# A change to a kernel

A Trainium2 kernel in raw Bass. Each change is traced through the code before it is run; then its result is given, and at the end why.

## The inputs

From the reference program:

~~~python
kernel_name = 'mk_conv_preact_d2_conv_nchw128_4916a9'
~~~

The reference program's inputs, by name, type and shape:

~~~text
x: float32 [8, 128, 256, 256]
L0_conv_w_c1: float32 [128, 512]
L0_conv_b_c1: float32 [128]
L0_conv_bn1_g: float32 [128]
L0_conv_bn1_b: float32 [128]
L0_conv_dw_w: float32 [128, 1, 3, 3]
L0_conv_dw_b: float32 [128]
L0_conv_gn_g: float32 [128]
L0_conv_gn_b: float32 [128]
L0_conv_pw1_w: float32 [128, 128]
L0_conv_pw1_b: float32 [128]
L0_conv_pw2_w: float32 [128, 128]
L0_conv_pw2_b: float32 [128]
L0_conv_w_c2: float32 [512, 128]
L0_conv_b_c2: float32 [512]
L0_conv_bn2_g: float32 [512]
L0_conv_bn2_b: float32 [512]
L1_conv_kernel: float32 [4, 4]
~~~

## The kernel

This version passes the check below. Parts that the changes do not touch are left out, as marked.

~~~python
import numpy as np
import concourse.bass as bass
from concourse import mybir
from contextlib import ExitStack
F32 = mybir.dt.float32
F32R = mybir.dt.float32r
BF16 = mybir.dt.bfloat16
ALU = mybir.AluOpType
ACT = mybir.ActivationFunctionType
AX = mybir.AxisListType
B, C, H, W = 8, 128, 256, 256
HW = H * W
H2, W2 = H // 2, W // 2
HW2 = H2 * W2
GRP = 4
NG = C // GRP
EPS = 1e-5
BANK = 512
TAPS = 9
BN_W = 6
# ... lines 21 to 30 left out
K_QM = K_M48 + 48
# ... lines 32 to 53 left out
    def __init__(self, engine, semaphore, base=0):
        self.engine, self.semaphore, self.base, self.n = engine, semaphore, base, 0
    def link(self, instruction):
        self.n += 1
        instruction.then_inc(self.semaphore, 1)
        self.engine.wait_ge(self.semaphore, self.base + self.n)
def build(nc, x, vec, wc1, pw1, pw2, wc2, kern, halo_k, const, out):
    z_d = nc.dram_tensor("z_scratch", (C, B, HW2), F32, kind="Internal").ap()
    u_d = nc.dram_tensor("u_scratch", (C, B, HW2), F32, kind="Internal").ap()
    y_d = nc.dram_tensor("y_scratch", (B, C, H, W), F32, kind="Internal").ap()
    with ExitStack() as keep:
# ... lines 65 to 67 left out
        KR = sbk("blur_taps", [128, 16])
        neg_half = sbk("neg_half", [128, NG])
        x_gmean = sbk("x_group_mean", [128, B])
        x_cmean = sbk("x_channel_mean", [128, B])
        z_sum = sbk("z_sum", [128, B * CH1])
        z_sq = sbk("z_sq", [128, B * CH1])
        sem = lambda name: keep.enter_context(nc.semaphore(name))
        keepers = dict(sem=sem, V=V, KR=KR, neg_half=neg_half,
                       x_gmean=x_gmean, x_cmean=x_cmean, z_sum=z_sum, z_sq=z_sq)
        phase_conv1(nc, keepers, x, vec, wc1, kern, halo_k, const, z_d)
        K = sbk("constants", [128, K_ALL])
        n128 = sbk("mean_over_channels", [128, 128])
        gram = sbk("gram", [128, C + 1])
        bands = [sbk(name, [rows, 4, cols], F32R) for name, rows, cols in (
            ("band_hi", 128, 128), ("band_lo", 128, 128), ("seam_band_hi", 96, 48), ("seam_band_lo", 96, 48))]
        keepers.update(K=K, n128=n128, gram=gram, bands=bands)
# ... lines 84 to 89 left out
        nm_b = sbk("neg_mean_all", [128, B * NG])
        rs_b = sbk("rstd_all", [128, B * NG])
        keepers.update(quarter=quarter, bn2_a=bn2_a, bn2_d=bn2_d, ll_sum=ll_sum, y_sq=y_sq, nm_b=nm_b, rs_b=rs_b)
        phase_tail(nc, keepers, wc2, x, u_d, y_d, out)
ROWS1 = 8
CH1 = H // ROWS1
RES = 20
STR = 4
# ... lines 98 to 104 stand in the diff
    seen = {}
    out = []
    for kind in order:
        out.append((kind, seen.get(kind, 0)))
# ... lines 109 to 120 left out
def phase_conv1(nc, kp, x, vec, wc1, kern, halo_k, const, z_d):
    V = kp["V"]
    CW = ROWS1 * W
    ZW = CW // 4
    with ExitStack() as ctx:
        sb = lambda name, shape, dt=F32: ctx.enter_context(nc.sbuf_tensor(name, shape, dt))
        ps = lambda name, shape: ctx.enter_context(nc.psum_tensor(name, shape, F32))
        sem = kp["sem"]
        home = sb("x_resident", [128, RES, CW])
        flow = sb("x_stream", [128, STR, CW])
        stats = sb("x_stats", [128, CH1 * CW // BANK, BN_W])
        g4 = sb("group_average", [128, C])
        w_ph = sb("w_phase", [128, 4, C])
        w_f = sb("w_folded", [128, 4, C])
# ... lines 135 to 141 stand in the diff
        rs = sb("x_rstd", [128, 1])
        negb = sb("group_mean_now", [128, 1])
        bias = sb("z_bias", [128, 1])
        zp = [ps(f"z_psum{i}", [128, ZW]) for i in range(ZP)]
        small = ps("small1", [128, 4])
        s_const = sem("const_loaded")
        s_set = sem("memsets_done")
        s_prep = sem("phase_weights_done")
        s_home = [sem(f"x_resident_loaded{i}") for i in range(RES)]
        s_flow = [sem(f"x_stream_loaded{i}") for i in range(STR)]
# ... lines 152 to 158 stand in the diff
        s_fold = sem("weights_folded")
        s_bmm = sem("bias_product_ready")
        s_bias = sem("bias_ready")
        s_evac = sem("z_evacuated")
# ... lines 163 to 167 left out
        def wait_loaded(engine, b, kind, i, last):
# ... lines 169 to 171 left out
            if last:
# ... lines 173 to 179 left out
        def _(sp):
            for dst, src in ((g4[:], const[:, K_G4:K_G4 + C]), (V[:], vec), (w_sub, wc1), (kp["KR"][:], kern)):
                sp.dma_start(dst, src).then_inc(s_const, 16)
            def fetch(b, kind, i, slot):
                dst, done = (home[:, i, :], s_home[i]) if kind == "a" else (flow[:, slot, :], s_flow[slot])
                c0 = chunk_of(kind, i) * CW
                sp.dma_start(dst, xv[bass.ds(b, 1), :, c0:c0 + CW].rearrange("b c n -> c (b n)")).then_inc(done, 16)
            def wait_taken(b, less, kind, i):
                if kind == "s":
                    sp.wait_ge(s_stat, b * CH1 - less * CH1 + COUNT_AT[(kind, i)] + 1)
                else:
                    sp.wait_ge(s_conv, b * CH1 - less * CH1 + CONV_AT[(kind, i)] + 1)
# ... lines 192 to 226 left out
        def _(pool):
            pool.memset(kp["neg_half"][:], -0.5).then_inc(s_set, 1)
            pool.wait_ge(s_set, 1)
            with pool.Fori(0, B) as b:
                pool.wait_ge(s_ve, b + 1)
                nc.gpsimd.tensor_tensor(rs[:], ve[:], kp["neg_half"][:, 0:1], ALU.pow).then_inc(s_rs, 1)
        @block.vector
        def _(dve):
            dve.wait_ge(s_const, 16 * 4)
            pair = w_sub.rearrange("p (a b) o -> p a b o", b=2)
            nc.vector.tensor_tensor(t_ab[:, 0:2, :], pair[:, :, 0, :], pair[:, :, 1, :], ALU.add).then_inc(s_prep, 1)
            nc.vector.tensor_tensor(t_ab[:, 2:4, :], pair[:, :, 0, :], pair[:, :, 1, :], ALU.subtract).then_inc(s_prep, 1)
            dve.wait_ge(s_prep, 2)
            tp = t_ab.rearrange("p (a b) o -> p a b o", b=2)
            wp = w_ph[:].rearrange("p (a b) o -> p a b o", b=2)
            nc.vector.tensor_tensor(wp[:, :, 0, :], tp[:, :, 0, :], tp[:, :, 1, :], ALU.add).then_inc(s_prep, 1)
# ... lines 243 to 249 stand in the diff
                    dve.wait_ge(s_flow[i % STR], (i // STR + 1) * 16)
                else:
                    wait_loaded(dve, b, kind, i, False)
                at = i if kind == "a" else STREAM_AT[(kind, i)] % STR
                at = i % STR if kind == "s" and prologue else at
                for k in range(CW // BANK):
# ... lines 256 to 301 stand in the diff
                    at = i if kind == "a" else (i if last else STREAM_AT[(kind, i)]) % STR
                    chunk = (home if kind == "a" else flow)[:, at, :]
                    px = chunk.rearrange("c (i a j e) -> c a e i j", a=2, e=2, j=W2)
                    for half in range(ZW // BANK):
                        rows = slice(half * 4, half * 4 + 4)
                        for p in range(4):
                            ins = nc.tensor.matmul(zp[q % ZP][:, half * BANK:(half + 1) * BANK],
# ... lines 309 to 314 stand in the diff
        @block.scalar
        def _(act):
            act.sem_inc(s_sq, ZP)
            for i in range(ZT):
                act.sem_inc(s_zst[i], 16)
            with act.Fori(0, B) as b:
                act.wait_ge(s_bias, b + 1)
                for q, (kind, i) in enumerate(CONVS):
                    act.wait_ge(s_conv, b * CH1 + q + 1)
                    act.wait_ge(s_zst[q % ZT], b * 16 * (CH1 // ZT) + 16 * (q // ZT + 1))
                    nc.scalar.activation(zt[:, q % ZT, :], zp[q % ZP][:], ACT.Identity, bias=bias[:],
                                         accum_out=kp["z_sum"][:, bass.ds(b * CH1 + q, 1)]).then_inc(s_evac, 1)
                    act.wait_ge(s_evac, b * CH1 + q + 1)
                    nc.scalar.activation(zp[q % ZP][:], zp[q % ZP][:], ACT.Square, bias=bias[:],
                                         accum_out=kp["z_sq"][:, bass.ds(b * CH1 + q, 1)]).then_inc(s_sq, 1)
                    chunk = chunk_of(kind, i)
                    act.dma_start(zv[bass.ds(b, 1), :, chunk * ZW:(chunk + 1) * ZW].rearrange("b c n -> c (b n)"),
                                  zt[:, q % ZT, :]).then_inc(s_zst[q % ZT], 16)
            for i in range(ZT):
                act.wait_ge(s_zst[i], 16 + 16 * B * CH1 // ZT)
# ... lines 335 to 340 left out
PR_SLOTS = 6
# ... lines 342 to 358 left out
ACT_BEFORE = [0]
# ... lines 360 to 365 left out
def phase_mix(nc, kp, pw1, pw2, const, z_d, u_d):
    K, V, n128, neg_half = kp["K"], kp["V"], kp["n128"], kp["neg_half"]
    gram = kp["gram"]
    with ExitStack() as ctx:
        sb = lambda name, shape, dt=F32: ctx.enter_context(nc.sbuf_tensor(name, shape, dt))
        ps = lambda name, shape: ctx.enter_context(nc.psum_tensor(name, shape, F32))
        sem = kp["sem"]
# ... lines 373 to 381 left out
        u_t = sb("u_tile", [128, 4, BANK])
        u_tr = sb("u_transposed", [128, 2, 4, C + 1])
        bst = kp["z_sum"][:, 0:STEPS * BN_W].rearrange("p (a b) -> p a b", b=BN_W)
        mv = sb("o_mean_var", [128, 2])
        waiter = sb("waiter2", [128, 1])
# ... lines 387 to 389 left out
        KR = kp["KR"]
# ... lines 391 to 397 left out
        small = ps("small2", [128, 4])
# ... lines 399 to 423 left out
        s_u = sem("u_ready")
# ... lines 425 to 430 left out
        uv = u_d.rearrange("c b n -> b c n")
# ... lines 432 to 453 left out
        def _(sp):
            sp.dma_start(K[:, 0:C], const[:, 0:C]).then_inc(s_id, 16)
            def load(e):
                if e >= Z_SLOTS:
                    sp.wait_ge(s_h, e - Z_SLOTS + 1)
                b, j = divmod(e, STEPS)
                sp.dma_start(z_in[:, e % Z_SLOTS, :], zv[b, :, j * BANK:(j + 1) * BANK]).then_inc(s_z[e % Z_SLOTS], 16)
            def store(l):
                sp.wait_ge(s_u, l + 1)
                b, j = divmod(l, STEPS)
                sp.dma_start(uv[b, :, j * BANK:(j + 1) * BANK], u_t[:, l % 4, :]).then_inc(s_ust[l % 4], 16)
            for p in range(-AHEAD, ALL2 + LEAVE):
                if p + AHEAD < ALL2:
                    load(p + AHEAD)
                if p == 0:
                    sp.dma_start(w1[:], pw1).then_inc(s_w, 16)
                    sp.dma_start(w2[:], pw2).then_inc(s_w, 16)
                    sp.dma_start(K[:, C:], const[:, C:]).then_inc(s_w, 16)
                if p >= LEAVE:
                    store(p - LEAVE)
            sp.wait_ge(s_w, 48)
            for i in range(4):
                sp.wait_ge(s_ust[i], 16 * ALL2 // 4)
        @block.gpsimd
        def _(pool):
            pool.memset(plane[:, 0:1, :], 0.0).then_inc(s_zero, 1)
            pool.memset(plane[:, 1:4 * BLOCKS + 2, 0:W2 + 2:W2 + 1], 0.0).then_inc(s_zero, 1)
            pool.memset(u_tr[:, :, :, C:C + 1], 1.0).then_inc(s_zero, 1)
            pool.memset(n128[:], 1.0 / C).then_inc(s_zero, 1)
            def gap(b):
                at = b * (STEPS + 1) + STEPS
                last = freed_by(at)
                if last is not None:
                    pool.wait_ge(s_u, last + 1)
# ... lines 488 to 493 left out
            for e in range(ALL2 + 1):
# ... lines 495 to 502 left out
                first = products[:, ACT_BEFORE[e] % PR_SLOTS, :]
# ... lines 504 to 514 left out
        def _(dve):
# ... lines 516 to 535 left out
            def residual(l):
                dve.wait_ge(s_p2, l + 1)
                if l >= 4:
                    dve.wait_ge(s_ust[l % 4], 16 * (l // 4))
                    dve.wait_ge(s_tr, l - 3)
                nc.vector.scalar_tensor_tensor(
                    u_t[:, l % 4, :].rearrange("p (r c) -> p r c", c=W2),
                    p2_p[:].rearrange("p (r c) -> p r c", c=W2), V[:, V_PW2B:V_PW2B + 1],
                    rows_of(l), ALU.add, ALU.add).then_inc(s_u, 1)
            def depthwise(e):
# ... lines 546 to 549 left out
                on_pe, on_dve, _ = split_of(e)
# ... lines 551 to 567 left out
            def norm_variance(b):
# ... lines 569 to 572 left out
                nc.vector.tensor_scalar(t[:, 2:3], t[:, 5:6], -1.0, EPS, ALU.mult, ALU.add).then_inc(s_pow, 1)
                ln.link(nc.vector.tensor_tensor(t[:, 8:9], V[:, V_DWB:V_DWB + 1], t[:, 4:5], ALU.subtract))
            def norm_fold(b):
# ... lines 576 to 578 left out
                nc.vector.scalar_tensor_tensor(t[:, 7:8], t[:, 8:9], t[:, 6:7], V[:, V_GNB:V_GNB + 1],
                                               ALU.mult, ALU.add).then_inc(s_ln, 1)
            def norm_bias(b):
                dve.wait_ge(s_lnb, b + 1)
                nc.vector.tensor_tensor(b1[:, b % 2:b % 2 + 1], small[:, 2:3], V[:, V_PW1B:V_PW1B + 1],
                                        ALU.add).then_inc(s_b1, 1)
            def add_gram(b):
                dve.wait_ge(s_gm, (b + 1) * STEPS)
                nc.vector.tensor_tensor(gram[:], gram[:], g_p[:, 0:C + 1], ALU.add).then_inc(s_gacc, 1)
# ... lines 588 to 629 left out
        def _(pe):
            pe.wait_ge(s_bn1, 1 + PE_MOST)
            pe.wait_ge(s_zero, 4)
            def taps_step(e):
# ... lines 634 to 636 left out
                count = split_of(e)[0]
                for k in range(count):
                    ins = nc.tensor.matmul(dw_p[e % 2][:], diag[:, k, :], tap(k, e),
                                           start=(k == 0), stop=(k == count - 1))
                ins.then_inc(s_dw, 1)
            def pw2_step(l):
                pe.wait_ge(s_g1, l + 1)
                if l >= 1:
                    pe.wait_ge(s_u, l)
# ... lines 646 to 653 left out
            def transpose_step(l):
                pe.wait_ge(s_u, l + 1)
                if l >= 2:
                    pe.wait_ge(s_ut, l - 1)
                for q in range(4):
                    ins = nc.tensor.transpose(tr_p[l % 2][:, q * C:(q + 1) * C],
                                              u_t[:, l % 4, q * C:(q + 1) * C], K[:, K_ID:K_ID + C])
                ins.then_inc(s_tr, 1)
            def gram_step(l):
# ... lines 663 to 666 left out
                for q in range(4):
                    ins = nc.tensor.matmul(g_p[:, 0:C + 1], u_tr[:, l % 2, q, 0:C], u_tr[:, l % 2, q, :],
                                           start=(j == 0 and q == 0), stop=(j == STEPS - 1 and q == 3))
                ins.then_inc(s_gm, 1)
            for p in range(LAG_DW, ALL2 + LEAVE + LAG_GRAM):
# ... lines 672 to 679 left out
                if j == LAG_STATS and 1 <= b <= B:
                    pe.wait_ge(s_lnm, b)
                    nc.tensor.matmul(small[:, 0:2], n128[:], t[:, 0:2], start=True, stop=True).then_inc(s_lna, 1)
                if j == LAG_STATS + 1 and 1 <= b <= B:
                    pe.wait_ge(s_ln, b)
                    nc.tensor.matmul(small[:, 2:3], w1[:], t[:, 7:8], start=True, stop=True).then_inc(s_lnb, 1)
# ... lines 686 to 692 left out
        def _(act):
            act.wait_ge(s_bn1, 1)
            act.wait_ge(s_zero, 2)
            def gelu_first(e):
                act.wait_ge(s_z[e % Z_SLOTS], 16 * (e // Z_SLOTS + 1))
                at = block_of(e)
                last = freed_by(at)
                if last is not None:
                    act.wait_ge(s_u, last + 1)
# ... lines 702 to 747 left out
UNITS = H // ROWS3
UW = ROWS3 * W // 4
XW = ROWS3 * W
XS = 4
US = 4
YS = 8
KS = 4
AHEAD3 = 2
# ... lines 756 to 763 stand in the diff
LINKS_GN = 7
FIRST, SECOND, MIDDLE, DRAIN, END = range(5)
def group_at(b, phase, k, lag):
    if phase == FIRST or (phase == SECOND and k < lag) or (phase == END and k >= lag):
        return None
    return b * NG - NG + (k - lag)
def phase_tail(nc, kp, wc2, x, u_d, y_d, out):
    K, V, neg_half, gram, quarter = kp["K"], kp["V"], kp["neg_half"], kp["gram"], kp["quarter"]
    bn2_a, bn2_d, ll_sum, y_sq = kp["bn2_a"], kp["bn2_d"], kp["ll_sum"], kp["y_sq"]
    x_gmean, x_cmean, KR = kp["x_gmean"], kp["x_cmean"], kp["KR"]
    nm_b, rs_b = kp["nm_b"], kp["rs_b"]
    with ExitStack() as ctx:
        sb = lambda name, shape, dt=F32: ctx.enter_context(nc.sbuf_tensor(name, shape, dt))
        ps = lambda name, shape: ctx.enter_context(nc.psum_tensor(name, shape, F32))
        sem = kp["sem"]
# ... lines 779 to 785 left out
        x_t = sb("x_tile", [128, XS, XW])
        u_t = sb("u_in", [128, US, UW])
        g_t = sb("gelu2_out", [128, 2, 2, UW])
        sums_t = sb("pair_sums", [128, 4, UW])
        d_t = sb("quad_sums", [128, XW])
        prod = d_t[:, 0:4 * C]
        junk = sb("junk3", [128, XW], BF16)
        band_hi, band_lo, sband_hi, sband_lo = kp["bands"]
        y_t = sb("y_tile", [128, YS, 2, GRP, W])
        y_hi = sb("y_hi", [128, 2, 2 * GRP, PADW], F32R)
        y_c = sb("y_centred_tile", [128, 2 * GRP, W])
        y_lo = sb("y_lo", [128, 2, 2 * GRP, PADW], F32R)
# ... lines 798 to 802 left out
        nm_s = sb("seam_neg_mean", [96, B * NQ])
        rs_s = sb("seam_rstd", [48, B * NQ])
        st = sb("gn2_columns", [128, 10])
        spread = sb("gn2_spread", [128, 2, NG])
# ... lines 807 to 812 stand in the diff
        s_w = sem("conv2_weights_loaded")
        s_set = sem("memsets_done3")
        s_lk = sem("vector_link3")
        s_v = sem("vector_result3")
# ... lines 817 to 819 left out
        s_ready = sem("rests_counted")
        s_x = [sem(f"x_in{i}") for i in range(XS)]
        s_u = [sem(f"u_in_loaded{i}") for i in range(US)]
        s_mm = sem("conv2_band_done")
# ... lines 824 to 829 stand in the diff
        s_whole = sem("y_of_batch_stored")
        s_ga = sem("gn2_columns_ready")
        s_gp = sem("gn2_product_ready")
# ... lines 833 to 837 left out
        s_in = [sem(f"y_loaded{i}") for i in range(YS)]
# ... lines 839 to 842 left out
        s_ev = sem("blur_half_taken")
        s_st = [sem(f"out_stored{i}") for i in range(YS)]
# ... lines 845 to 851 left out
        xv = x.rearrange("b c h w -> b c (h w)")
        uv = u_d.rearrange("c b n -> b c n")
        yv = y_d.rearrange("b c h w -> b c (h w)")
# ... lines 855 to 860 stand in the diff
            with engine.Fori(2, B) as b:
                body(b, MIDDLE)
            body(B, DRAIN)
            body(B + 1, END)
        @block.sync
        def _(sp):
# ... lines 867 to 875 stand in the diff
                             ).then_inc(s_x[k % XS], 16)
            def load_group(b, k):
                g = k - LAG_LOAD
                n = group_at(b, MIDDLE, k, LAG_LOAD)
                if g == 0:
                    for i in range(XS):
                        sp.wait_ge(s_yst[i], b * (16 * UNITS // XS) + 16)
                    sp.sem_inc(s_whole, 1)
                slot = g % YS
                sp.wait_ge(s_st[slot], b * (32 * NG // YS) - 32 * NG // YS + 32 * (g // YS) + 32)
                for t in range(2):
                    sp.dma_start(y_t[:, slot, t], yr[bass.ds(n * GRP, GRP), t * 128:(t + 1) * 128, :].rearrange(
                        "c p w -> p c w")).then_inc(s_in[slot], 16)
                if g % QUAD == 0:
                    q = g // QUAD
                    sp.wait_ge(s_sc, b * NQ - NQ + q + 1)
# ... lines 892 to 904 stand in the diff
                n = group_at(b, MIDDLE, k - QUAD + 1, LAG_SEAM)
                sp.wait_ge(s_sev, b * NQ - NQ + q + 1)
                for i in range(q * QUAD, q * QUAD + QUAD):
                    sp.wait_ge(s_st[i % YS], b * (32 * NG // YS) - 32 * NG // YS + 32 * (i // YS) + 64)
                sp.dma_start(ov[bass.ds(n * GRP, 16), 127:130, :], keep_t[:, q % KS, :]).then_inc(s_sst[q % KS], 16)
            def body(b, phase):
                for k in range(LAG_SEAM if phase == END else UNITS):
                    if phase <= MIDDLE:
# ... lines 913 to 920 stand in the diff
            for i in range(YS):
                sp.wait_ge(s_st[i], 32 + 32 * B * NG // YS)
            for i in range(KS):
                sp.wait_ge(s_sst[i], 16 + 16 * B * NQ // KS)
        @block.gpsimd
        def _(pool):
            for y in (y_hi, y_lo):
                for cols in (slice(0, 2), slice(2 + W, PADW)):
                    pool.memset(y[:, :, :, cols].bitcast(F32), 0.0).then_inc(s_set, 1)
            pool.memset(quarter[:], 1.0 / GRP).then_inc(s_set, 1)
            for y in (seam_hi, seam_lo):
                for cols in (slice(0, 2), slice(2 + W, PADW)):
                    pool.memset(y[:, cols].bitcast(F32), 0.0).then_inc(s_set, 1)
            pool.wait_ge(s_v, 5)
            nc.gpsimd.tensor_tensor(t4[:, 2, :], t4[:, 1, :], neg_half[:, 0:4], ALU.pow).then_inc(s_rs, 1)
            def rests(b, phase, k):
                g = k - LAG_SPLIT
                h = g % 2
                at = b * NG - NG + g
# ... lines 940 to 943 left out
                for t in range(2):
                    part = slice(t * GRP, (t + 1) * GRP)
                    nc.gpsimd.tensor_tensor(
                        y_lo[:, h, part, 2:2 + W], y_c[:, part, :],
                        y_hi[:, h, part, 2:2 + W].bitcast(F32), ALU.subtract).then_inc(s_lo, 1)
                if g % QUAD == 2:
                    pool.wait_ge(s_sc, b * NQ - NQ + g // QUAD + 3)
                    nc.gpsimd.tensor_tensor(seam_lo[:, 2:2 + W], seam_c[:],
# ... lines 952 to 957 stand in the diff
                        pool.wait_ge(s_gve, b)
                        nc.gpsimd.tensor_tensor(st[:, 8:9], st[:, 7:8], neg_half[:, 0:1], ALU.pow).then_inc(s_grs, 1)
            phases(pool, body)
        @block.vector
        def _(dve):
# ... lines 963 to 965 left out
            dve.sem_inc(s_s1, 4)
            dve.sem_inc(s_ev, 2)
            lk.link(nc.vector.memset(ones[:], 1.0))
            lk.link(nc.vector.tensor_scalar(neg_gm[:], x_gmean[:], -1.0, None, ALU.mult))
            nc.vector.tensor_scalar(mean_u[:], gram[:, C:C + 1], 1.0 / N, None, ALU.mult).then_inc(s_v, 1)
            dve.wait_ge(s_p, 1)
            nc.vector.tensor_copy(mean_row[:], cv[0][0:1, 0:C]).then_inc(s_v, 1)
            dve.wait_ge(s_p, 2)
            nc.vector.scalar_tensor_tensor(cov[:], gram[:, 0:C], 1.0 / N, cv[1][:, 0:C],
                                           ALU.mult, ALU.subtract).then_inc(s_v, 1)
            dve.wait_ge(s_p, 3)
            nc.vector.tensor_tensor(prod, w[:], cv[2][:], ALU.mult).then_inc(s_v, 1)
            dve.wait_ge(s_p, 4)
            b2 = V[:, V_BC2:V_BC2 + 4]
            lk.link(nc.vector.tensor_tensor(t4[:, 0, :], cv[3][:, 0:4], b2, ALU.add))
            nc.vector.tensor_scalar(t4[:, 1, :], cv[3][:, 4:8], EPS, None, ALU.add).then_inc(s_v, 1)
            lk.link(nc.vector.tensor_tensor(t4[:, 3, :], b2, t4[:, 0, :], ALU.subtract))
            nc.vector.tensor_scalar(d_t[:, 4 * C:8 * C], band_lo[:].bitcast(F32).rearrange("p k m -> p (k m)"), 0.0, None,
                                    ALU.not_equal, ALU.add, accum_out=rest_n[:]).then_inc(s_v, 1)
            dve.wait_ge(s_rs, 1)
            lk.link(nc.vector.tensor_tensor(bn2_a[:], t4[:, 2, :], V[:, V_BN2G:V_BN2G + 4], ALU.mult))
            lk.link(nc.vector.tensor_tensor(t4[:, 4, :], t4[:, 3, :], bn2_a[:], ALU.mult))
# ... lines 988 to 998 stand in the diff
                dv = d_t[:].rearrange("c (i a j e) -> c a e i j", a=2, e=2, j=W2)
                sv = sums_t[:].rearrange("c (a p) (i j) -> c a p i j", p=2, j=W2)
# ... lines 1001 to 1011 stand in the diff
                n = group_at(b, MIDDLE, k, LAG_BLUR)
                dve.wait_ge(s_t, b * (2 * NG) - 2 * NG + 2 * g + t + 1)
                nc.vector.scalar_tensor_tensor(y_t[:, g % YS, t], bl[t][:], rs_b[:, bass.ds(n, 1)],
                                               y_t[:, g % YS, t], ALU.mult, ALU.add).then_inc(s_ev, 1)
            def take_seam(b, k):
                q = (k - LAG_BLUR) // QUAD
# ... lines 1018 to 1020 left out
                nc.vector.scalar_tensor_tensor(keep_t[:, q % KS, :], small[0:48, 0:W], rs_s[:, bass.ds(at, 1)],
                                               keep_t[:, q % KS, :], ALU.mult, ALU.add).then_inc(s_sev, 1)
            def body(b, phase):
# ... lines 1024 to 1032 stand in the diff
                            "p b k -> p (b k)"), AX.X))
                        gl.link(nc.vector.tensor_tensor(st[:, 1:2], x_cmean[:, bass.ds(c, 1)],
                                                        x_gmean[:, bass.ds(c, 1)], ALU.subtract))
                        gl.link(nc.vector.scalar_tensor_tensor(st[:, 2:3], st[:, 0:1], 2.0 / NCH, st[:, 1:2],
                                                               ALU.mult, ALU.add))
                        gl.link(nc.vector.reduce_sum(st[:, 4:5], y_sq[:, bass.ds(c, 1), :].rearrange(
                            "p b k -> p (b k)"), AX.X))
                        nc.vector.tensor_scalar(st[:, 3:4], st[:, 4:5], 1.0 / NCH, None, ALU.mult).then_inc(s_ga, 1)
                    if done and k == 2:
                        dve.wait_ge(s_grs, b)
                        dve.wait_ge(s_gl, b * LINKS_GN)
                        for j, col in enumerate((9, 8)):
                            nc.vector.tensor_scalar(spread[:, j, :], K[:, K_GM:K_GM + NG], st[:, col:col + 1],
                                                    None, ALU.mult)
                            ins = nc.vector.tensor_scalar(spread_s[:, j, :], K[:, K_QM:K_QM + NQ], st[:, col:col + 1],
                                                          None, ALU.mult)
# ... lines 1049 to 1055 stand in the diff
                        gl.link(nc.vector.tensor_tensor(st[:, 6:7], st[:, 5:6], st[:, 5:6], ALU.mult))
                        nc.vector.scalar_tensor_tensor(st[:, 7:8], small[:, 1:2], EPS, st[:, 6:7],
                                                       ALU.add, ALU.subtract).then_inc(s_gve, 1)
                        gl.link(nc.vector.scalar_tensor_tensor(st[:, 9:10], st[:, 5:6], -1.0,
                                                               x_gmean[:, bass.ds(c, 1)], ALU.mult, ALU.subtract))
                        assert gl.n == LINKS_GN
                    if done and k == 2:
                        dve.wait_ge(s_gp, b * 2)
                        nc.vector.tensor_copy(nm_b[:, bass.ds(c * NG, NG)], small[:, 0:NG])
                        nc.vector.tensor_copy(rs_b[:, bass.ds(c * NG, NG)], small[:, NG:2 * NG])
                        nc.vector.tensor_copy(nm_s[:, bass.ds(c * NQ, NQ)], small[0:96, 2 * NG:2 * NG + NQ])
                        nc.vector.tensor_copy(rs_s[:, bass.ds(c * NQ, NQ)],
                                              small[0:48, 2 * NG + NQ:2 * NG + 2 * NQ]).then_inc(s_tab, 1)
                        dve.wait_ge(s_tab, b)
                    if group_at(b, phase, k, LAG_BLUR) is not None:
                        if (k - LAG_BLUR) % QUAD == QUAD - 1:
# ... lines 1072 to 1076 left out
        def _(pe):
            pe.wait_ge(s_v, 1)
            nc.tensor.matmul(cv[0][0:1, 0:C], mean_u[:], K[:, K_ID:K_ID + C], start=True, stop=True).then_inc(s_p, 1)
            pe.wait_ge(s_v, 2)
            nc.tensor.matmul(cv[1][:, 0:C], mean_row[:], mean_row[:], start=True, stop=True).then_inc(s_p, 1)
            pe.wait_ge(s_w, 16)
            pe.wait_ge(s_v, 3)
            nc.tensor.matmul(cv[2][:], cov[:], w[:], start=True, stop=True).then_inc(s_p, 1)
            pe.wait_ge(s_v, 4)
            for s in range(4):
                nc.tensor.matmul(cv[3][:, s:s + 1], w[:, s * C:(s + 1) * C], mean_u[:], start=True, stop=True)
                ins = nc.tensor.matmul(cv[3][:, 4 + s:5 + s], prod[:, s * C:(s + 1) * C], ones[:], start=True, stop=True)
            ins.then_inc(s_p, 1)
            pe.wait_ge(s_v, 6)
            nc.tensor.matmul(cv[0][0:1, 0:1], rest_n[:], ones[:], start=True, stop=True).then_inc(s_p, 1)
            pe.sem_inc(s_mm, 16)
# ... lines 1093 to 1095 left out
            def convolve(b, phase, k):
                pe.wait_ge(s_u[k % US], b * (16 * UNITS // US) + 16 * (k // US) + 16)
                for s in range(4):
                    if s % 2 == 0:
                        pe.wait_ge(s_ge, b * (4 * UNITS) + 4 * k + s + 1)
                    else:
                        pe.wait_ge(s_s1, b * (2 * UNITS) + 2 * k + s // 2 + 3)
                    if s == 2 and phase >= SECOND:
# ... lines 1104 to 1107 left out
                        if k % QUAD == 0 and (phase == MIDDLE or k > LAG_BLUR + QUAD - 1):
                            pe.wait_ge(s_sev, b * NQ - NQ + (k - 1 - LAG_BLUR) // QUAD + 1)
                    nc.tensor.matmul(cv[s][:], w[:, s * C:(s + 1) * C], u_t[:, k % US, :],
                                     start=True, stop=True).then_inc(s_mm, 1)
            def blur(b, k, t, products):
# ... lines 1113 to 1117 left out
                pe.wait_ge(s_ev, 2 * at + t + 1)
                for m, (wt, y) in enumerate(products):
                    if m == 1:
                        pe.wait_ge(s_lo, 2 * at + t + 1)
                    for kw in range(4):
                        for c in range(2):
                            ch = t * GRP + 2 * c
                            ins = nc.tensor.matmul(bl[t][:, 2 * c:2 * c + 2, :], wt[:, kw, :],
# ... lines 1126 to 1128 left out
                ins.then_inc(s_t, 1)
            def seam(b, phase, k, products):
# ... lines 1131 to 1134 left out
                if phase <= MIDDLE:
                    pe.wait_ge(s_ge, b * (4 * UNITS) + 4 * k + 3 + 4)
# ... lines 1137 to 1140 left out
                for m, (wt, y) in enumerate(products):
                    for kw in range(4):
                        ins = nc.tensor.matmul(small[0:48, 0:W], wt[:, kw, :], y[:, kw:kw + W],
                                               start=(m == 0 and kw == 0),
                                               stop=(m == len(products) - 1 and kw == 3))
                ins.then_inc(s_smm, 1)
            def gn2_average(b, phase):
                pe.wait_ge(s_ga, b)
                if phase <= MIDDLE:
                    pe.wait_ge(s_ge, b * (4 * UNITS) + 4 + 3 + 4)
                else:
                    pe.wait_ge(s_sev, b * NQ - NQ - 1)
                nc.tensor.matmul(small[:, 0:2], K[:, K_G4:K_G4 + C], st[:, 2:4], start=True, stop=True).then_inc(s_gp, 1)
            def gn2_tables(b, phase):
                pe.wait_ge(s_gsp, b)
                if phase <= MIDDLE:
                    pe.wait_ge(s_ge, b * (4 * UNITS) + 8 + 3 + 4)
# ... lines 1158 to 1188 left out
        def _(act):
# ... lines 1190 to 1194 left out
            for i in range(YS):
                act.sem_inc(s_st[i], 32)
# ... lines 1197 to 1199 left out
            def gelus(b, k):
                act.wait_ge(s_s1, b * (2 * UNITS) + 2 * k + 2)
                for s in range(4):
                    act.wait_ge(s_mm, b * (4 * UNITS) + 4 * k + s + 1 + 16)
                    more = {"accum_out": ll_sum[:, bass.ds(b, 1), k]} if s == 0 else {}
                    to = g_t[:, k % 2, s // 2, :] if s % 2 == 0 else cv[s][:]
                    nc.scalar.activation(to, cv[s][:], ACT.Gelu, scale=bn2_a[:, s:s + 1],
                                         bias=bn2_d[:, s:s + 1], **more).then_inc(s_ge, 1)
            def finish(b, k):
                i = k % XS
                act.wait_ge(s_y, b * UNITS + k + 1)
                act.dma_start(yv[bass.ds(b, 1), :, k * XW:(k + 1) * XW].rearrange("b c n -> c (b n)"),
                              x_t[:, i, :]).then_inc(s_yst[i], 16)
# ... lines 1213 to 1218 stand in the diff
                n = group_at(b, MIDDLE, k, LAG_SPLIT)
                slot = g % YS
                act.wait_ge(s_in[slot], b * (32 * NG // YS) - 32 * NG // YS + 32 * (g // YS) + 32)
                if g == 0:
                    act.wait_ge(s_tab, b)
                if not (phase == SECOND and g < 2):
                    act.wait_ge(s_t, b * (2 * NG) - 2 * NG + 2 * (g - 2) + 2)
                if not (phase == SECOND and g == 0):
                    act.wait_ge(s_lo, b * (2 * NG) - 2 * NG + 2 * g)
                src = y_t[:, slot].rearrange("p t c w -> p (t c) w")
                nc.scalar.activation(y_hi[:, h, :, 2:2 + W], src, ACT.Identity,
                                     bias=nm_b[:, bass.ds(n, 1)]).then_inc(s_hi, 1)
                nc.scalar.activation(y_c[:], src, ACT.Identity,
                                     bias=nm_b[:, bass.ds(n, 1)]).then_inc(s_c, 1)
            def split_seam(b, phase, k):
                q = (k - LAG_SPLIT) // QUAD
                at = b * NQ - NQ + q
                act.wait_ge(s_sin[q % 2], b * (32 * NQ // 2) - 32 * NQ // 2 + 32 * (q // 2) + 32)
                if not (phase == SECOND and q == 0):
                    act.wait_ge(s_smm, at)
                nc.scalar.activation(seam_hi[:, 2:2 + W], seam_t[:, q % 2, :], ACT.Identity,
                                     bias=nm_s[:, bass.ds(at, 1)]).then_inc(s_shi, 1)
# ... lines 1241 to 1250 stand in the diff
                    if group_at(b, phase, k, LAG_SPLIT) is not None:
# ... lines 1252 to 1257 stand in the diff
def kernel(x, L0_conv_w_c1, L0_conv_b_c1, L0_conv_bn1_g, L0_conv_bn1_b, L0_conv_dw_w, L0_conv_dw_b,
           L0_conv_gn_g, L0_conv_gn_b, L0_conv_pw1_w, L0_conv_pw1_b, L0_conv_pw2_w, L0_conv_pw2_b,
           L0_conv_w_c2, L0_conv_b_c2, L0_conv_bn2_g, L0_conv_bn2_b, L1_conv_kernel):
    import concourse.bacc as bacc
# ... lines 1262 to 1296 left out
~~~

## The check

Each version is built for the chip and then run in the instruction-level simulator with its race detector on. The run must end, and the outputs must be finite and agree with the reference within bounds. A version can fail by a data race, a semaphore race, a deadlock, NaN or inf, wrong values, a read of memory that it has not written, or a refusal by the build. The simulator fills memory that was never written with NaN and refuses most reads of bytes that still belong to an earlier tile. The race detector takes semaphore waits and drains, with what follows from them, as order. Queue order serves between TensorE's matmuls and transposes, except in the row-tile case below; on another engine it does not order a compute instruction's write after an earlier compute instruction's read, whatever the distance. It also counts as data races, when nothing orders them, two engines on one PSUM bank and 32-partition quadrant, reads included; two matmuls from different row tiles of one tiling mode into one bank and quadrant; and two Pool instructions in which different Q7 cores both read or both write the same 16 partitions, the cores being counted from each operand's start partition. A wait on an engine's compute instruction covers its earlier compute instructions. Most reads of SBUF or PSUM bytes last written under another tensor's name are refused, padding included.

## Change 1, to the kernel above

~~~diff
--- before.py
+++ after.py
@@ -98,7 +98,8 @@
 AGAIN = CH1 - RES
 ZP = 6
 ZT = 2
-LINKS1 = 5
+LINKS1 = 6
+EARLY = CH1 - 4
 CONV_ORDER = "aaaaraaaaaaaaarrraarraaararrarrr"
 LOAD_ORDER = "sssssaaarsasraaaasrraaararssasasarrraaaraarr"
 def numbered(order):
@@ -135,7 +136,10 @@
         zt = sb("z_tile", [128, ZT, ZW])
         w_sub = zt[:, 0, 0:4 * C].rearrange("p (s o) -> p s o", o=C)
         t_ab = zt[:, 1, 0:4 * C].rearrange("p (s o) -> p s o", o=C)
-        mv = sb("x_mean_var", [128, 2])
+        g_early = sb("group_average_early", [128, C])
+        g_late = sb("group_average_late", [128, C])
+        cols = sb("x_columns", [128, 4])
+        cm = sb("channel_mean_now", [128, 1])
         waiter = sb("waiter1", [128, 1])
         d = sb("x_dev", [128, 1])
         ve = sb("x_var_eps", [128, 1])
@@ -152,7 +156,8 @@
         s_stat = sem("x_chunk_counted")
         s_conv = sem("x_chunk_convolved")
         s_link = sem("vector_link1")
-        s_mv = sem("channel_stats_ready")
+        s_mv = sem("channel_columns_ready")
+        s_agg = sem("chunks_aggregated")
         s_avg = sem("group_average_ready")
         s_ve = sem("variance_ready")
         s_rs = sem("rstd_ready")
@@ -243,7 +248,9 @@
             nc.vector.tensor_tensor(wp[:, :, 1, :], tp[:, :, 0, :], tp[:, :, 1, :], ALU.subtract).then_inc(s_prep, 1)
             dve.wait_ge(s_prep, 4)
             nc.vector.tensor_scalar(w_ph[:], w_ph[:], 0.5, None, ALU.mult).then_inc(s_prep, 1)
-            dve.wait_ge(s_prep, 5)
+            nc.vector.tensor_scalar(g_early[:], g4[:], EARLY / CH1, None, ALU.mult).then_inc(s_prep, 1)
+            nc.vector.tensor_scalar(g_late[:], g4[:], 1.0 - EARLY / CH1, None, ALU.mult).then_inc(s_prep, 1)
+            dve.wait_ge(s_prep, 7)
             def count(b, q, prologue):
                 kind, i = COUNTS[q]
                 if kind == "s" and prologue:
@@ -256,46 +263,59 @@
                     piece = (home if kind == "a" else flow)[:, at, k * BANK:(k + 1) * BANK]
                     ins = nc.vector.bn_stats(stats[:, q * (CW // BANK) + k, :], piece)
                 ins.then_inc(s_stat, 1)
+            def columns(b, late):
+                first, last = (EARLY, CH1) if late else (0, EARLY)
+                per = CW // BANK
+                dve.wait_ge(s_stat, b * CH1 + last)
+                nc.vector.memset(waiter[:], 0.0)
+                at = 2 if late else 0
+                nc.vector.bn_aggr(cols[:, at:at + 2], stats[:, first * per:last * per, :].rearrange(
+                    "p a b -> p (a b)")).then_inc(s_agg, 1)
+                dve.wait_ge(s_agg, b * 2 + 1 + late)
+                nc.vector.scalar_tensor_tensor(cols[:, at + 1:at + 2], cols[:, at:at + 1], cols[:, at:at + 1],
+                                               cols[:, at + 1:at + 2], ALU.mult, ALU.add).then_inc(s_mv, 1)
             def fold(b):
-                dve.wait_ge(s_stat, b * CH1 + CH1)
-                nc.vector.memset(waiter[:], 0.0)
-                nc.vector.bn_aggr(mv[:], stats[:].rearrange("p a b -> p (a b)")).then_inc(s_mv, 1)
-                dve.wait_ge(s_mv, b * 2 + 1)
+                columns(b, 1)
                 ch = Chain(dve, s_link, b * LINKS1)
-                dve.wait_ge(s_avg, b * 2 + 1)
-                ch.link(nc.vector.tensor_copy(kp["x_gmean"][:, bass.ds(b, 1)], small[:, 0:1]))
-                ch.link(nc.vector.tensor_copy(kp["x_cmean"][:, bass.ds(b, 1)], mv[:, 0:1]))
-                ch.link(nc.vector.tensor_tensor(d[:], mv[:, 0:1], small[:, 0:1], ALU.subtract))
-                ch.link(nc.vector.scalar_tensor_tensor(d[:], d[:], d[:], mv[:, 1:2], ALU.mult, ALU.add))
+                dve.wait_ge(s_avg, b + 1)
                 ch.link(nc.vector.tensor_copy(negb[:], small[:, 0:1]))
-                nc.vector.tensor_copy(mv[:, 1:2], d[:]).then_inc(s_mv, 1)
-                dve.wait_ge(s_avg, b * 2 + 2)
-                nc.vector.tensor_scalar(ve[:], small[:, 1:2], EPS, None, ALU.add).then_inc(s_ve, 1)
+                ch.link(nc.vector.scalar_tensor_tensor(d[:], negb[:], negb[:], small[:, 1:2],
+                                                       ALU.mult, ALU.subtract))
+                nc.vector.tensor_scalar(ve[:], d[:], -1.0, EPS, ALU.mult, ALU.add).then_inc(s_ve, 1)
+                ch.link(nc.vector.scalar_tensor_tensor(cm[:], cols[:, 0:1], EARLY / (CH1 - EARLY), cols[:, 2:3],
+                                                       ALU.mult, ALU.add))
+                ch.link(nc.vector.tensor_scalar(cm[:], cm[:], 1.0 - EARLY / CH1, None, ALU.mult))
+                ch.link(nc.vector.tensor_copy(kp["x_cmean"][:, bass.ds(b, 1)], cm[:]))
+                ch.link(nc.vector.tensor_copy(kp["x_gmean"][:, bass.ds(b, 1)], negb[:]))
                 dve.wait_ge(s_rs, b + 1)
                 nc.vector.tensor_scalar(w_f[:], w_ph[:], rs[:], None, ALU.mult).then_inc(s_fold, 1)
+                assert ch.n == LINKS1
+            def fold_bias(b):
                 dve.wait_ge(s_bmm, b + 1)
                 dve.wait_ge(s_sq, b * CH1 + ZP)
                 nc.vector.tensor_scalar(bias[:], small[:, 2:3], -1.0, None, ALU.mult).then_inc(s_bias, 1)
-                assert ch.n == LINKS1
             for q in range(CH1):
                 count(0, q, True)
+                if q == EARLY - 1:
+                    columns(0, 0)
             with dve.Fori(0, B - 1) as b:
                 fold(b)
-                for q in range(CH1):
+                count(b + 1, 0, False)
+                fold_bias(b)
+                for q in range(1, CH1):
                     count(b + 1, q, False)
+                    if q == EARLY - 1:
+                        columns(b + 1, 0)
             fold(B - 1)
+            fold_bias(B - 1)
         @block.tensor
         def _(pe):
             pe.wait_ge(s_const, 16 * 4)
             def body(b, last):
-                pe.wait_ge(s_mv, b * 2 + 1)
-                nc.tensor.matmul(small[:, 0:1], g4[:], mv[:, 0:1], start=True, stop=True).then_inc(s_avg, 1)
                 pe.wait_ge(s_mv, b * 2 + 2)
-                nc.tensor.matmul(small[:, 1:2], g4[:], mv[:, 1:2], start=True, stop=True).then_inc(s_avg, 1)
+                nc.tensor.matmul(small[:, 0:2], g_early[:], cols[:, 0:2], start=True, stop=False)
+                nc.tensor.matmul(small[:, 0:2], g_late[:], cols[:, 2:4], start=False, stop=True).then_inc(s_avg, 1)
                 pe.wait_ge(s_fold, b + 1)
-                for p in range(4):
-                    ins = nc.tensor.matmul(small[:, 2:3], w_f[:, p, :], negb[:], start=(p == 0), stop=(p == 3))
-                ins.then_inc(s_bmm, 1)
                 for q, (kind, i) in enumerate(CONVS):
                     wait_loaded(pe, b, kind, i, last)
                     pe.wait_ge(s_sq, b * CH1 + max(q, ZP - 1) + 1)
@@ -309,6 +329,10 @@
                                                    w_f[:, p, :], px[:, p // 2, p % 2, rows, :],
                                                    start=(p == 0), stop=(p == 3))
                     ins.then_inc(s_conv, 1)
+                    if q == 0:
+                        for p in range(4):
+                            ins = nc.tensor.matmul(small[:, 2:3], w_f[:, p, :], negb[:], start=(p == 0), stop=(p == 3))
+                        ins.then_inc(s_bmm, 1)
             with pe.Fori(0, B - 1) as b:
                 body(b, False)
             body(B - 1, True)
@@ -756,8 +780,8 @@
 LAG_SPLIT = 3
 LAG_BLUR = 4
 LAG_LOAD = AHEAD3 + 1
-LAG_STORE = AHEAD3 + LAG_BLUR + 1
-LAG_SEAM = LAG_STORE + 2
+LAG_STORE = LAG_BLUR + 1
+LAG_SEAM = AHEAD3 + LAG_BLUR + 3
 PADW = W + 4
 QUAD = 4
 NQ = NG // QUAD
@@ -807,6 +831,8 @@
         spread_s = sb("gn2_seam_spread", [128, 2, NQ])
         rest_n = sb("rests_of_partition", [128, 1])
         rest_i = sb("rests", [1, 1], mybir.dt.int32)
+        sums_of = [sums_t[:], y_t[:, 4].rearrange("p t c w -> p (t c w)").rearrange("p (s n) -> p s n", s=4)]
+        quads_of = [d_t[:], y_t[:, 5].rearrange("p t c w -> p (t c w)")]
         cv = [ps(f"conv2_psum{s}", [128, BANK]) for s in range(4)]
         bl = [ps(f"blur_psum{t}", [128, GRP, W]) for t in range(2)]
         small = cv[2]
@@ -824,6 +850,7 @@
         s_ge = sem("gelu2_done")
         s_s1 = sem("pair_sums_done")
         s_s2 = sem("quad_sums_done")
+        s_q1 = sem("odd_sums_done")
         s_y = sem("y_ready")
         s_sq = sem("y_squared")
         s_yst = [sem(f"y_stored{i}") for i in range(XS)]
@@ -855,6 +882,10 @@
         yr = y_d.rearrange("b c h w -> (b c) h w")
         ov = out.rearrange("b c h w -> (b c) h w")
         block = ctx.enter_context(nc.Block())
+        def quad_views(k):
+            dv = quads_of[k % 2].rearrange("c (i a j e) -> c a e i j", a=2, e=2, j=W2)
+            sv = sums_of[k % 2].rearrange("c (a p) (i j) -> c a p i j", p=2, j=W2)
+            return dv[:, :, 0], dv[:, :, 1], sv[:, :, 0], sv[:, :, 1]
         def phases(engine, body):
             body(0, FIRST)
             body(1, SECOND)
@@ -867,9 +898,10 @@
             sp.dma_start(w[:], wc2).then_inc(s_w, 16)
             def load_unit(b, k):
                 sp.wait_ge(s_sq, b * UNITS + k + 1)
-                sp.dma_start(u_t[:, k % US, :],
-                             uv[bass.ds(b, 1), :, k * UW:(k + 1) * UW].rearrange("b c n -> c (b n)")
-                             ).then_inc(s_u[k % US], 16)
+                for i in range(k + 1 if k else 0, min(k + 2, UNITS)):
+                    sp.dma_start(u_t[:, i % US, :],
+                                 uv[bass.ds(b, 1), :, i * UW:(i + 1) * UW].rearrange("b c n -> c (b n)")
+                                 ).then_inc(s_u[i % US], 16)
                 sp.wait_ge(s_yst[k % XS], b * (16 * UNITS // XS) + 16 * (k // XS) + 16)
                 sp.dma_start(x_t[:, k % XS, :],
                              xv[bass.ds(b, 1), :, k * XW:(k + 1) * XW].rearrange("b c n -> c (b n)")
@@ -892,13 +924,6 @@
                     sp.dma_start(seam_t[:, q % 2, :], yr[bass.ds(n * GRP, 16), 125:131, :]).then_inc(s_sin[q % 2], 16)
                     sp.wait_ge(s_sst[q % KS], b * (16 * NQ // KS) - 16 * NQ // KS + 16 * (q // KS) + 16)
                     sp.dma_start(keep_t[:, q % KS, :], yr[bass.ds(n * GRP, 16), 127:130, :]).then_inc(s_sin[q % 2], 16)
-            def store_group(b, k):
-                g = k - LAG_STORE
-                n = group_at(b, MIDDLE, k, LAG_STORE)
-                for t in range(2):
-                    sp.wait_ge(s_ev, b * (2 * NG) - 2 * NG + 2 * g + t + 3)
-                    sp.dma_start(ov[bass.ds(n * GRP, GRP), t * 128:(t + 1) * 128, :].rearrange("c p w -> p c w"),
-                                 y_t[:, g % YS, t]).then_inc(s_st[g % YS], 16)
             def store_seam(b, k):
                 g = k - LAG_SEAM
                 q = g // QUAD
@@ -913,8 +938,6 @@
                         load_unit(b, k)
                     if group_at(b, phase, k, LAG_LOAD) is not None:
                         load_group(b, k)
-                    if group_at(b, phase, k, LAG_STORE) is not None:
-                        store_group(b, k)
                     if group_at(b, phase, k, LAG_SEAM) is not None and (k - LAG_SEAM) % QUAD == QUAD - 1:
                         store_seam(b, k)
             phases(sp, body)
@@ -952,6 +975,10 @@
                                             seam_hi[:, 2:2 + W].bitcast(F32), ALU.subtract).then_inc(s_slo, 1)
             def body(b, phase):
                 for k in range(LAG_SPLIT if phase == END else UNITS):
+                    if phase == FIRST:
+                        pool.wait_ge(s_s2, k + 1)
+                        _, odd, first, second = quad_views(k)
+                        nc.gpsimd.tensor_tensor(odd, first, second, ALU.subtract).then_inc(s_q1, 1)
                     if group_at(b, phase, k, LAG_SPLIT) is not None:
                         rests(b, phase, k)
                     if k == 1 and SECOND <= phase <= DRAIN:
@@ -988,11 +1015,11 @@
             nc.vector.tensor_tensor(bn2_d[:], t4[:, 4, :], V[:, V_BN2B:V_BN2B + 4], ALU.add).then_inc(s_bn2, 1)
             dve.wait_ge(s_p, 5)
             nc.vector.tensor_copy(rest_i[:], cv[0][0:1, 0:1]).then_inc(s_ready, 1)
-            def pairs(b, k):
+            def pairs(b, k, sums):
                 for p in range(2):
                     dve.wait_ge(s_ge, b * (4 * UNITS) + 4 * k + 2 * p + 2 + 4)
                     for m, op in enumerate((ALU.add, ALU.subtract)):
-                        ins = nc.vector.tensor_tensor(sums_t[:, 2 * m + p, :], g_t[:, k % 2, p, :], cv[2 * p + 1][:], op)
+                        ins = nc.vector.tensor_tensor(sums[:, 2 * m + p, :], g_t[:, k % 2, p, :], cv[2 * p + 1][:], op)
                     ins.then_inc(s_s1, 1)
             def quads(b, k):
                 dve.wait_ge(s_s1, b * (2 * UNITS) + 2 * k + 2 + 4)
@@ -1001,11 +1028,15 @@
                 for e, op in enumerate((ALU.add, ALU.subtract)):
                     ins = nc.vector.tensor_tensor(dv[:, :, e], sv[:, :, 0], sv[:, :, 1], op)
                 ins.then_inc(s_s2, 1)
-            def residual(b, k):
+            def even_quads(k):
+                dve.wait_ge(s_s1, 2 * k + 2 + 4)
+                even, _, first, second = quad_views(k)
+                nc.vector.tensor_tensor(even, first, second, ALU.add).then_inc(s_s2, 1)
+            def residual(b, k, quads):
                 i = k % XS
                 dve.wait_ge(s_x[i], b * (16 * UNITS // XS) + 16 * (k // XS) + 16)
                 dve.wait_ge(s_s2, b * UNITS + k + 1)
-                nc.vector.scalar_tensor_tensor(x_t[:, i, :], d_t[:], 0.5, x_t[:, i, :],
+                nc.vector.scalar_tensor_tensor(x_t[:, i, :], quads, 0.5, x_t[:, i, :],
                                                ALU.mult, ALU.add).then_inc(s_y, 1)
             def take(b, k, t):
                 g = k - LAG_BLUR
@@ -1024,9 +1055,19 @@
                 c = b - 1
                 done = SECOND <= phase <= DRAIN
                 gl = Chain(dve, s_gl, c * LINKS_GN)
+                if phase == FIRST:
+                    for k in range(UNITS + 1):
+                        if k < UNITS:
+                            pairs(0, k, sums_of[k % 2])
+                        if k >= 1:
+                            dve.wait_ge(s_q1, k)
+                            residual(0, k - 1, quads_of[(k - 1) % 2])
+                        if k < UNITS:
+                            even_quads(k)
+                    return
                 for k in range(LAG_BLUR if phase == END else UNITS):
                     if phase <= MIDDLE:
-                        pairs(b, k)
+                        pairs(b, k, sums_t)
                     if done and k == 1:
                         dve.wait_ge(s_sq, b * UNITS + XS)
                         gl.link(nc.vector.reduce_sum(st[:, 0:1], ll_sum[:, bass.ds(c, 1), :].rearrange(
@@ -1049,7 +1090,7 @@
                         ins.then_inc(s_gsp, 1)
                     if phase <= MIDDLE:
                         quads(b, k)
-                        residual(b, k)
+                        residual(b, k, d_t[:])
                     if done and k == 1:
                         dve.wait_ge(s_gp, b * 2 - 1)
                         gl.link(nc.vector.tensor_copy(st[:, 5:6], small[:, 0:1]))
@@ -1213,6 +1254,13 @@
                 act.wait_ge(s_sq, b * UNITS + k + XS)
                 nc.scalar.activation(junk[:], x_t[:, i, :], ACT.Square, bias=neg_gm[:, bass.ds(b, 1)],
                                      accum_out=y_sq[:, bass.ds(b, 1), k]).then_inc(s_sq, 1)
+            def store_group(b, k):
+                g = k - LAG_STORE
+                n = group_at(b, MIDDLE, k, LAG_STORE)
+                for t in range(2):
+                    act.wait_ge(s_ev, b * (2 * NG) - 2 * NG + 2 * g + t + 3)
+                    act.dma_start(ov[bass.ds(n * GRP, GRP), t * 128:(t + 1) * 128, :].rearrange("c p w -> p c w"),
+                                  y_t[:, g % YS, t]).then_inc(s_st[g % YS], 16)
             def split(b, phase, k):
                 g = k - LAG_SPLIT
                 h = g % 2
@@ -1241,10 +1289,15 @@
                 nc.scalar.activation(seam_c[:], seam_t[:, q % 2, :], ACT.Identity,
                                      bias=nm_s[:, bass.ds(at, 1)]).then_inc(s_sc, 1)
             def body(b, phase):
-                for k in range(LAG_SPLIT if phase == END else UNITS):
+                for k in range(LAG_STORE if phase == END else UNITS):
                     if phase <= MIDDLE:
                         gelus(b, k)
-                    if k >= 1 and phase <= MIDDLE:
+                    if phase == FIRST:
+                        if k >= 2:
+                            finish(b, k - 2)
+                        if k == UNITS - 1:
+                            finish(b, k - 1)
+                    elif k >= 1 and phase <= MIDDLE:
                         finish(b, k - 1)
                     elif k == 0 and SECOND <= phase <= DRAIN:
                         finish(b - 1, UNITS - 1)
@@ -1252,6 +1305,8 @@
                         split(b, phase, k)
                         if (k - LAG_SPLIT) % QUAD == 2:
                             split_seam(b, phase, k)
+                    if group_at(b, phase, k, LAG_STORE) is not None:
+                        store_group(b, k)
             phases(act, body)
             for i in range(XS):
                 act.wait_ge(s_yst[i], 16 + 16 * B * UNITS // XS)
~~~

### Trace

1. Hunks in order.
   - Constants: LINKS1=6, EARLY=28.
   - Phase 1 tiles: `g_early`, `g_late`, `cols`, `cm` replace `mv`. New semaphore `s_agg`.
   - Vector setup: two scaled copies of `g4`, `s_prep` to 7.
   - `columns`, `fold`, `fold_bias`: `cols`, `small[:,0:3]`, `s_mv`, `s_avg`, `s_link`.
   - PE: one accumulated average, with the bias product moved after convolution q=0.
   - Tail constants: LAG_STORE 7→5, LAG_SEAM stays 9.
   - `sums_of`/`quads_of` borrow `y_t[:,4]` and `y_t[:,5]`. New `s_q1`, `quad_views`.
   - `load_unit`: u loads run one unit ahead (`u_t`, `s_u`).
   - `store_group` moves from SP to ACT.
   - Pool takes the odd quad sums in FIRST, DVE gets a FIRST loop, and ACT delays `finish` in FIRST.

2. Space in phase 1. home 163840 + flow 32768 + stats 3072 + g4 512 + w_ph 2048 + w_f 2048 + zt 4096 = 208384. z_sum and z_sq add 2048, KR 64, neg_half 128, the two means 64: 210688. The new `g_early` and `g_late` add 1024: 211712. Against about 212,800 bytes, about 1,100 bytes remain for V and the narrow columns. V's width is in left-out lines. Nothing printed exceeds the limit.

3. Are the statistics right? `cols` holds (mean, mean²+var) for 28 and 4 chunks, and the weights 0.875 and 0.125 sum both. d = mean² − E[x²], and ve = −d+EPS. cm = (7·m_e + m_l)·0.125. The algebra agrees. Links are negb, d, cm, cm, x_cmean, x_gmean: 6, which equals LINKS1.

4. Semaphores there. For b=0 the early call gives s_agg 1 and s_mv 1, the late call 2 and 2. For b=1 they are 3 and 4. PE waits `s_mv, b * 2 + 2` and DVE `s_avg, b + 1`, one increment per batch. Next-batch `cols` writes come after DVE has passed s_avg, so PE's reads are over. `w_f` for b+1 is written after s_avg b+2, which PE posts after all convolutions of b. `g_early`/`g_late` are written before `s_prep` 7, long before s_mv.

5. Does the bias move deadlock? `fold_bias(b)` now follows `count(b + 1, 0, False)`. PE can run q=0 of b on s_sq ≥ 32b+6, which needs only the squares of b−1, so s_bmm is posted. COUNTS itself is in left-out lines, but LOAD_ORDER starts "sssss" over 4 stream slots, so the fifth s waits for the first to be counted; a resident chunk counted first would have stalled the earlier version. COUNTS[0] is therefore a stream chunk, whose slot was last used by a convolution of b−1. No cycle forms. PSUM: PE writes `small[:,2:3]` only after `s_fold`, behind DVE's reads of columns 0:2, and DVE reads it after s_bmm.

6. `load_unit`. The printed lines are:
   `sp.wait_ge(s_sq, b * UNITS + k + 1)`, then `for i in range(k + 1 if k else 0, min(k + 2, UNITS))` issuing `u_t[:, i % US, :]`, and only then the wait on `s_yst`.
   With US=4: k=0 loads u0,u1; k=1 loads u2; k=2 loads u3; k=3 loads u4, slot 0; k=31 loads nothing. Unit k+1 reuses the slot of unit k−3. Before, unit k reused that of k−4.

7. What does the s_sq wait prove? ACT has `act.wait_ge(s_sq, b * UNITS + k + XS)` ahead of square k, and that square then increments s_sq. At b=0, k=0 this requires 4 before any square exists, so s_sq starts with 4 preset increments; DVE's `b * UNITS + XS` agrees. The preset line itself is left out, but the value 4 is forced. The load at k therefore waits for k−3 squares, up to unit k−4.

8. Middle trips. In MIDDLE, `finish(b, k - 1)` stands at ACT step k after `gelus(b, k)`. Square k−4 thus follows gelus of k−3, whose `s_mm` waits cover all four convolutions of k−3. In FIRST the delay puts square j at step j+2, which proves even more. At b=1, k=0: the wait is 33, square 28 is done, gelus 29 is past, and slots 0 and 1 (units 28, 29) are free. These trips close.

9. First trips, b=0. k=0: wait 1; k=1: wait 2; k=2: wait 3; k=3: wait 4. All four are met by the preset alone. Does any other SP wait intervene? The `s_yst` waits for k=0..2 ask for 16, also the preset (the final wait is 16 + 16·B·UNITS/XS). `load_group` and `store_seam` are skipped in FIRST, since group_at returns None. So SP issues u0, u1, x0, u2, x1, u3, x2, u4 with no wait on s_u or on any convolution. Load u4 writes `u_t[:, 0, :]` while u0 may still be landing there, and before PE has read unit 0 in `nc.tensor.matmul(cv[s][:], w[:, s * C:(s + 1) * C], u_t[:, k % US, :]`. The previous code first reused slot 0 at k=4 on s_sq ≥ 5, meaning square 0.

10. Could queue order save it? The Trainium skill's DMA page states that two DMAs through one queue are not ordered in their writes, and that only the full completion semaphore gives order. u0 and u4 are thus unordered writes to the same bytes, and u4's write is unordered with PE's read of unit 0. Both also raise `s_u[0]`, so PE's wait for 16 can be met by a mixture; that is a second fault of the same line. The two overlapping writes come at the very start of the tail, before PE's convolution wait, which follows the whole s_v/s_p setup.

11. FIRST quad sums. `pairs(0,k)` rewrites sums of k−2 after DVE passed s_q1 ≥ k−1, so Pool has read them. `even_quads(k)` waits s_s1 = 2k+6, an increment by DVE after `residual(0, k-2)`, which covers that read. Slots 4 and 5 of y_t are reloaded only after group 0's `s_yst` waits for batch 0. This part is ordered.

12. `store_group` on ACT. At step k it waits for `take` of group k−5, done at DVE step k−1, whose split was ACT step k−2. END runs k=0..4, storing groups 251..255. No cycle appears in the printed lines.

13. Weighing: phase 1 holds as far as printed. The certain fault is u4 at b=0, k=3, present on every schedule because preset counts satisfy its only guard. It should be reported as a data race on `u_t` slot 0; the `s_u[0]` semaphore race ranks after it, and wrong values behind both.

Verdict before the run: it fails with a data race (chance of passing: 4 in 100).

### Result

The version failed with a data race.

~~~text
RaceCondition: Single-core race (core 0)
WRITE(u_in) without proper synchronization with prior op WRITE(u_in) that updates u_in_loaded0 to 16, but this WRITE only waited on u_in_loaded0 >= 0. Both are SDMA packets (numbered per (queue, engine) ring, over the whole run, in the order their producers registered them): prior is packets on HWDGE queue of SP (qSPDynamicHW) engines 0,1,2,3,4,5,6,7,8,9,10,11,12,13,14,15 (#873 on engine 0); current is packets on HWDGE queue of SP (qSPDynamicHW) engines 0,1,2,3,4,5,6,7,8,9,10,11,12,13,14,15 (#880 on engine 0): same ring (engine 0), but no packet from #873 up to (not including) #880 carries DMB [cut]
Prior Instruction I-18751 :  SP DMACopy wait:S[y_squared]>=1 out=[dt.float32@u_in_set:[[2048, 128], [1, 512]]] in=[dt.float32@u_scratch_set:[[131072, 128], [1, 512]]] queue=qSPDynamicHW mode=Copy oob_is_err=True cce_op=AluOpType.bypass single_packet=False ant_dge_precooked=True  update:S[u_in_loaded0]+=16
Current Instruction I-18764 :  SP DMACopy wait:S[y_squared]>=4 out=[dt.float32@u_in_set:[[2048, 128], [1, 512]]] in=[dt.float32@u_scratch_set+2048:[[131072, 128], [1, 512]]] queue=qSPDynamicHW mode=Copy oob_is_err=True cce_op=AluOpType.bypass single_packet=False ant_dge_precooked=True  update:S[u_in_loaded0]+=16
~~~

## Trying a fix

Step 9 found it: #873 (I-18751, `y_squared` >= 1) is u0 and #880 (I-18764, source offset 2048, >= 4) is u4, both on `u_in_loaded0`. The message is cut after "DMB". Loading unit k+1 needs square k-3, hence count k+2.

~~~diff
--- before.py
+++ after.py
@@ -898,5 +898,5 @@
             sp.dma_start(w[:], wc2).then_inc(s_w, 16)
             def load_unit(b, k):
-                sp.wait_ge(s_sq, b * UNITS + k + 1)
+                sp.wait_ge(s_sq, b * UNITS + k + 2)
                 for i in range(k + 1 if k else 0, min(k + 2, UNITS)):
                     sp.dma_start(u_t[:, i % US, :],
~~~

u4 now needs count 5, one real square, behind the gelus and convolutions of unit 0, so both the writes and the `s_u[0]` increments are ordered; u1 of a later batch needs square 29 of the one before. Square k-3 comes at ACT step k-2, or k-1 in FIRST, and needs no load beyond k-1, so no cycle appears. The risk left is a fault in phase 1 or in the moved stores that the first one hid. Chance of passing: 82 in 100.

The patched version passed the check.

The pass confirms that count k+2 closes the race on slot 0 and brings no deadlock in the simulator; the patched version was not run on a chip. The patch cures the fault but orders more than needed. "Loading unit k+1 needs square k-3" is too strong: step 8 shows count k+1 enough in MIDDLE. Unit k+1 now waits for the same square as before the change, so the lead of one square is lost, though its load still stands ahead of the x load of unit k, and x loads wait one square longer. By the printed code, the old guard with one added wait, for `s_mm` >= 20 (16 preset and unit 0's four products) ahead of the u4 load at k=3 of FIRST, would also do.

## Why change 1 failed

The deciding rule is on the Trainium skill's DMA page: DMAs on one queue are not ordered in their writes, and only the full completion count orders them. The kernel before the change reused slot 0 at k=4, on `s_sq` >= 5, which meant square 0, after unit 0's convolutions. A chip could be harmed too: nothing keeps u4 from landing before u0, or before PE reads unit 0.

The trace in hindsight. The forecast was right. Step 9 decided it, with step 7's count of 4 presets and step 10's DMA ordering rule. A detail of step 8 needs correcting: in FIRST square 30 comes at ACT step 31, that is j+1, because of the extra `finish(b, k - 1)` at k = UNITS − 1; that is still after gelus 31, so its trips close. Step 5 inferred COUNTS[0], whose lines are left out, from LOAD_ORDER, and step 7 inferred the preset from the printed waits; the message bears out the latter. The patched version's pass supports, in the simulator only, steps 2 to 5, 11 and 12; it does not test step 8's claim, since the patch raised that guard on every trip. The second fault named in step 10, mixed increments on `s_u[0]`, is absent from the patched version: u4 is issued only after PE has passed its wait for u0.

To carry over. When a prefetch is moved one unit ahead in a ring of slots, recompute which earlier unit its old guard proves finished, and test the first slot reuse separately where preset increments can meet that guard.
